# A change to a kernel

A Trainium2 kernel in raw Bass. Each change is traced through the code before it is run; then its result is given, and at the end why.

## The inputs

From the reference program:

~~~python
kernel_name = 'mk_perceiver_d1_seqx_r2_7116a6'
~~~

The reference program's inputs, by name, type and shape:

~~~text
x: float32 [1, 512, 512]
ctx_1024: float32 [1, 8192, 512]
L0_xattn_gamma_x: float32 [512]
L0_xattn_beta_x: float32 [512]
L0_xattn_gamma_l: float32 [512]
L0_xattn_beta_l: float32 [512]
L0_xattn_Wq: float32 [512, 512]
L0_xattn_Wkv: float32 [512, 1024]
L0_xattn_Wo: float32 [512, 512]
L0_attn_Wq: float32 [8, 512, 512]
L0_attn_bq: float32 [8, 512]
L0_attn_Wk: float32 [8, 512, 512]
L0_attn_bk: float32 [8, 512]
L0_attn_Wv: float32 [8, 512, 512]
L0_attn_bv: float32 [8, 512]
L0_attn_Wo: float32 [8, 512, 512]
L0_attn_bo: float32 [8, 512]
L0_attn_ln1_s: float32 [8, 512]
L0_attn_ln1_b: float32 [8, 512]
L0_attn_Wf1: float32 [8, 512, 2048]
L0_attn_bf1: float32 [8, 2048]
L0_attn_Wf2: float32 [8, 2048, 512]
L0_attn_bf2: float32 [8, 512]
L0_attn_ln2_s: float32 [8, 512]
L0_attn_ln2_b: float32 [8, 512]
L0_ffn_controller: float32 [512, 16, 4]
L0_ffn_f1: float32 [512, 16, 4, 64]
L0_ffn_f2: float32 [16, 4, 64, 512]
L0_ffn_bias: float32 [16, 4, 64]
~~~

## The kernel

This version passes the check below. Parts that the changes do not touch are left out, as marked.

~~~python
from contextlib import ExitStack
import numpy as np
import concourse.bass as bass
from concourse import mybir
F32 = mybir.dt.float32
F16 = mybir.dt.float16
BF16 = mybir.dt.bfloat16
ALU = mybir.AluOpType
ACT = mybir.ActivationFunctionType
AX_X = mybir.AxisListType.X
P = 128
TOK = 512
D = 512
TT = TOK // P
# ... lines 15 to 20 left out
KB = CTX_BLOCKS + TOK // BLK
# ... lines 22 to 26 left out
F2, KQVO, F1 = 0, 4, 8
# ... lines 28 to 46 left out
def product3(pe, out, lhs, rhs, first, last, **kw):
# ... lines 48 to 50 left out
    return pe.matmul(out, ll, rh, start=False, stop=last, **kw)
def latents_phase(k):
    nc = k.nc
    sems = []
    with ExitStack() as ctx:
# ... lines 56 to 60 left out
        wkv = slots(k.wt_hi, 4, 4, F32, 2 * D)
        wkv_g = slots(k.wt_hi, 8, 4, F32, 2 * D)
        wkv_hi = slots(k.wt_lo, 4, 2, F16, 2 * D)
# ... lines 64 to 77 left out
        tp = [ctx.enter_context(nc.psum_tensor(f"tp{i}", [P, TOK], F32)) for i in range(2)]
# ... lines 79 to 91 left out
        with nc.Block() as block:
# ... lines 93 to 132 left out
            def _(dve):
                v = nc.vector
                def norm(n, src, dst, eps):
# ... lines 136 to 147 left out
                    for t in range(TT):
                        v.tensor_scalar(dst[:, t, :], src[:, t, :], mv[:, t, 0:1], rstd[:, t:t + 1],
# ... lines 150 to 273 left out
def context_phase(k):
    nc = k.nc
    with ExitStack() as ctx:
# ... lines 277 to 310 left out
        hi_pieces, lo_pieces = (w[:].rearrange("p a c n -> p (a c) n") for w in (k.wt_hi, k.wt_lo))
# ... lines 312 to 633 left out
def attention_phase(k):
# ... lines 635 to 637 left out
    CUT = [1024 - P] * (PAIRS - 1) + [TOK]
    FIRST_PIECE = KB - PIECES
    TURN = KB - 2
    with ExitStack() as ctx:
# ... lines 642 to 650 left out
        sums = [rows(k.h_lo, 8, 4), slots(k.wt_lo, 0, 1, F32, 2 * TOK)[:, 0]]
        rmax = sb("rmax", [P, UNITS], F32)
        rneg = sb("rneg", [P, UNITS], F32)
        zero = sb("zero", [P, P], F16)
        o_sum, o_raw = (slots(w, 1, 2, F32, D) for w in (k.wt_hi, k.wt_lo))
# ... lines 656 to 658 left out
        pv = pb("pv", [P, TOK], F32)
        side = pb("side", [P, TOK], F32)
# ... lines 661 to 672 left out
        hi_pieces, lo_pieces, staged_pieces = (w[:].rearrange("p a c n -> p (a c) n") for w in (k.wt_hi, k.wt_lo, k.stage))
# ... lines 674 to 683 left out
        with nc.Block() as block:
# ... lines 685 to 750 left out
            def _(dve):
# ... lines 752 to 765 left out
                def row_sum(p, b, j):
                    step = p * STEPS + SUB * b + j
                    mine = slice(CUT[p], 2 * TOK)
# ... lines 769 to 785 left out
                def out_scale(p, half, total, raw):
                    part = slice(half * TOK // 2, (half + 1) * TOK // 2)
# ... lines 788 to 800 left out
                for p in range(PAIRS):
                    if p >= 2:
                        dve.wait_ge(sums_ready, p - 1)
                    v.memset(sums[p % 2][:, CUT[p]:2 * TOK], 0.0).then_inc(dve_cleared, 1)
# ... lines 805 to 832 left out
            def _(act):
# ... lines 834 to 852 left out
                def weight_high(p, b):
                    n = b - FIRST_PIECE
                    a.activation(hi_pieces[:, bass.ds(4 * XWO + n, 1), :],
                                 staged_pieces[:, bass.ds(n, 1), :], ACT.Copy).then_inc(w_hi, 1)
# ... lines 857 to 867 left out
                for p in range(PAIRS):
# ... lines 869 to 875 left out
                    if p == PAIRS - 1:
                        for b in range(2, KB):
# ... lines 878 to 883 left out
                            if b >= FIRST_PIECE:
                                weight_high(p, b)
# ... lines 886 to 896 left out
            def _(pe):
# ... lines 898 to 913 left out
                def scores(p, b, i, j):
# ... lines 915 to 919 left out
                    for s in range(2):
                        out, cols = sc[j % 2][:, s * TOK:(s + 1) * TOK], slice(j * P, (j + 1) * P)
# ... lines 922 to 924 left out
                def weigh(p, b, i, j, last):
# ... lines 926 to 930 left out
                    for s in range(2):
                        rows = slice(s * HD, (s + 1) * HD)
                        m = t_.matmul(pv[rows, :], vb[slot][:, j, rows], probs[j][:, s * TOK:(s + 1) * TOK],
                                      start=False, stop=last)
# ... lines 935 to 945 left out
                def row_sums(p):
# ... lines 947 to 949 left out
                    for s in range(2):
                        m = t_.matmul(side[s * HD:(s + 1) * HD, :], k.ones[:, 0:HD],
                                      sums[p % 2][:, s * TOK:(s + 1) * TOK], start=True, stop=True)
                    m.then_inc(sums_ready, 1)
                def block_steps(p, b, i=0):
                    last = isinstance(i, int) and b == KB - 1
                    for j in range(0, SUB, 2):
                        for n in range(2):
                            if j + 2 < SUB:
                                scores(p, b, i, j + 2 + n)
                            elif not last:
# ... lines 961 to 970 left out
                        for n in range(2):
                            weigh(p, b, i, j + n, last and j + n == SUB - 1)
# ... lines 973 to 990 left out
                def project(t, c):
                    toks = slice(t * P, (t + 1) * P)
                    product3(t_, sc[t // 2][:, t % 2 * TOK:(t % 2 + 1) * TOK], (k.o_hi[:, c, toks], k.o_lo[:, c, toks]),
                             (k.wt_hi[:, XWO, c, :], k.wt_lo[:, XWO, c, :]), c == 0, False)
# ... lines 995 to 1009 left out
HALF = TOK // 2
# ... lines 1011 to 1015 left out
VALUE_PARTS = [(at, slice(0, TOK)) for at in range(CH - 1)] + [(CH - 1, slice(0, HALF)), (CH - 1, slice(HALF, TOK))]
# ... lines 1017 to 1020 left out
def layers_phase(k):
    nc = k.nc
    with ExitStack() as ctx:
# ... lines 1024 to 1029 left out
        wt_hi, wt_lo = k.wt_hi, k.wt_lo
        stage = [k.stage[:, n] for n in range(STAGES)]
        xt_hi, xt_lo = k.xt_hi, k.xt_lo
        h_hi = sb("h_hi", [P, FT, TOK], F16)
# ... lines 1034 to 1038 left out
        val_hi = h_lo[:, 0:4, :].bitcast(F16)
# ... lines 1040 to 1099 left out
        def source(l, c):
            if c < KQVO:
                w = k.wf2[l, c * D:(c + 1) * D, :]
            elif is_last(l):
                w = k.ef1[:, (c - KQVO) * D:(c - KQVO + 1) * D]
            elif c < F1:
                w = (k.wk, k.wq_l, k.wv, k.wo)[c - KQVO][l + 1]
# ... lines 1107 to 1110 left out
        with nc.Block() as block:
            @block.sync
            def _(sp):
# ... lines 1114 to 1117 left out
                def broadcast(dst, vecs, l, done):
                    for n, b in enumerate(vecs):
                        sp.dma_start(dst[:, n, :], b[l].unsqueeze(0).to_broadcast([P, D])).then_inc(done, 16)
# ... lines 1121 to 1146 left out
            def _(pool):
# ... lines 1148 to 1156 left out
                def body(l):
                    def f2_low(c):
                        for n in range(4):
                            pool.wait_ge(w_hi, 32 + 48 * l + 4 * c + n + 1)
                            g.tensor_tensor(wt_lo[:, c, n, :], stage[stage_of(c)][:, n, :], wt_hi[:, c, n, :],
# ... lines 1162 to 1177 left out
            def _(dve):
                v = nc.vector
                def weight_low(done, slot, st, n):
                    dve.wait_ge(w_hi, done)
                    v.tensor_tensor(wt_lo[:, slot, n, :], stage[st][:, n, :], wt_hi[:, slot, n, :],
# ... lines 1183 to 1269 left out
                def body(l):
                    last = is_last(l)
                    m0 = TT + 2 * TT * l
                    dve.wait_ge(cur_done, l + 1)
                    def elu1(i, dst, **kw):
# ... lines 1275 to 1278 left out
                        v.scalar_tensor_tensor(out=dst[:, at, :], in0=flat(group_bank[i]),
# ... lines 1280 to 1352 left out
                    for quarter in range(8):
# ... lines 1354 to 1358 left out
                        for n in range(2):
                            piece = 2 * quarter + n
                            weight_low(32 + 48 * l + 16 + piece + 1, KQVO + piece // 4, stage_of(KQVO + piece // 4), piece % 4)
                    dve.wait_ge(bc_ff_in, 48 * l + 48)
                    for t in range(TT):
# ... lines 1364 to 1367 left out
                        if t and last:
# ... lines 1369 to 1373 left out
                        if t == 1 and not last:
# ... lines 1375 to 1378 left out
                        if last:
# ... lines 1380 to 1386 left out
            def _(act):
                a = nc.scalar
                def weight_high(slot, st, n):
                    a.activation(wt_hi[:, slot, n, :], stage[st][:, n, :], ACT.Copy).then_inc(w_hi, 1)
# ... lines 1391 to 1404 left out
                def body(l):
                    last = is_last(l)
                    m0 = TT + 2 * TT * l
                    def chunk_piece(c, n):
                        if n == 0:
                            act.wait_ge(staged[stage_of(c)], 64 * l + 16 * (c // STAGES + 1))
                        weight_high(c, stage_of(c), n)
# ... lines 1412 to 1464 left out
                    def hidden(j):
# ... lines 1466 to 1471 left out
                        if j % 4 == 3:
# ... lines 1473 to 1476 left out
                            for n in range(2):
# ... lines 1478 to 1480 left out
                                chunk_piece(KQVO + piece // 4, piece % 4)
# ... lines 1482 to 1489 left out
                    for t in range(TT):
# ... lines 1491 to 1494 left out
                        if t and last:
# ... lines 1496 to 1499 left out
            def _(pe):
# ... lines 1501 to 1508 left out
                for t in range(TT):
                    rows = slice(t * P, (t + 1) * P)
                    c = PAIRS - 1
                    product3(t_, mm[t][:], (k.o_hi[:, c, rows], k.o_lo[:, c, rows]),
                             (wt_hi[:, XWO, c, :], wt_lo[:, XWO, c, :]), False, True).then_inc(projected, 1)
                pe.wait_ge(vec_in, 64)
                pe.wait_ge(zeroed, 1)
                t_.transpose(tok[0][:, 0:P], vec_rows[:, 0, :], k.ident[:])
                t_.transpose(tok[1][:, 0:P], vec_rows[:, 1, :], k.ident[:]).then_inc(cols_ready, 1)
                for t in range(TT - 1):
                    transposes(t, t)
                def body(l):
                    last = is_last(l)
                    m0 = TT + 2 * TT * l
                    def project(out, chunk, at, first, count, ready=None):
                        toks, cols_ = slice(first * P, (first + count) * P), slice(at * P, (at + 1) * P)
                        base = first % 2 if chunk >= F1 else first
                        out = flat(out)[:, base * P:(base + count) * P]
                        for c in range(CH):
                            x = product3(t_, out, (wt_hi[:, chunk, c, cols_], wt_lo[:, chunk, c, cols_]),
                                         (xt_hi[:, c, toks], xt_lo[:, c, toks]), c == 0, c == CH - 1)
                        if ready is not None:
                            x.then_inc(ready, 1)
                    pe.wait_ge(w_lo_dve, 32 * l + 16)
                    pe.wait_ge(xt_lo_done, m0 - 1)
                    pe.wait_ge(f1_gelu, 32 * l + 4)
                    for at in range(CH):
                        if at == CH - 1:
                            transposes(m0 - 1, TT - 1)
                        project(group_bank[at], KQVO + K_, at, 0, TT - 1)
                    pe.wait_ge(xt_lo_done, m0)
                    for at in range(CH):
                        project(group_bank[at], KQVO + K_, at, TT - 1, 1, proj_ready)
                    pe.wait_ge(tok_biased, 2 * TT * l + 2)
                    for i in range(CH, GROUPS_LAYER):
                        if i >= CH + 3:
                            used = i - CH - 2 if i < GROUPS_LAYER - 1 else 2 * CH
                            pe.wait_ge(proj_used, GROUPS_LAYER * l + used)
                        project(group_bank[i], KQVO + i // CH, i % CH, 0, TT, proj_ready)
                    def attention_out(t, c):
                        rows = slice(t * P, (t + 1) * P)
                        x = product3(t_, attn_out[t], (val_hi[:, c, rows], val_lo[:, c, rows]),
                                     (wt_hi[:, KQVO + 3, c, :], wt_lo[:, KQVO + 3, c, :]), c == 0, c == CH - 1)
                        if c == CH - 1:
                            x.then_inc(tok_ready, 1)
                    for t, c in ((0, 0), (0, 1), (0, 2), (1, 0), (0, 3), (1, 1), (1, 2), (1, 3)):
                        pe.wait_ge(val_lo_done, PARTS * l + c + 1)
                        attention_out(t, c)
                    pe.wait_ge(tok_biased, 2 * TT * l + 2)
                    pe.wait_ge(val_lo_done, PARTS * l + PARTS)
                    for c in range(CH):
                        attention_out(2, c)
                    for c in range(2):
                        attention_out(3, c)
                    transposes(m0 + 0, 0)
                    for c in range(2, CH):
                        attention_out(3, c)
                    pe.wait_ge(w_lo_dve, 32 * l + 32)
                    pe.wait_ge(proj_used, GROUPS_LAYER * l + GROUPS_LAYER)
                    pe.wait_ge(xt_lo_done, m0 + 1)
                    for f in range(4):
                        if f == 2:
                            transposes(m0 + 1, 1)
                        project(mm[f], F1, f, 0, 1)
                    pe.wait_ge(xt_lo_done, m0 + 2)
                    for f in range(4):
                        project(mm[f], F1, f, 1, 1, f1_ready)
                    for j in range(4, 32):
                        half, f = j // FT, j % FT
                        if j == SECOND_TILES[0]:
                            transposes(m0 + 2, 2)
                        if j == SECOND_TILES[1]:
                            transposes(m0 + 3, 3)
                        if j == FT:
                            pe.wait_ge(xt_lo_done, m0 + 4)
                        pe.wait_ge(f1_gelu, 32 * l + j + 1)
                        project(mm[j % 4], F1 + f // 4, f % 4, 2 * half, 2, f1_ready)
                    pe.wait_ge(w_lo_pool, 16 * l + 16)
                    for t in range(TT):
                        rows = slice(t * P, (t + 1) * P)
# ... lines 1589 to 1595 stand in the diff
                                         f == 0, f == FT - 1)
                        x.then_inc(tok_ready, 1)
                over_layers(pe, body)
NE, ES, ESZ = 16, 4, 64
EX = NE * ES
GROUPS = TOK // NE
TILE_GROUPS = P // NE
EP = EX // 2
QUADS = EX * GROUPS // P
C_GROUP, C_HALF, C_TIE, C_COLS = 0, 8, 72, 88
def expert_phase(k):
    nc = k.nc
    LATE = TT - 1
    EARLY_TOK = LATE * P
    BLOCKS_OF_PAIRS = EP // 8
    with ExitStack() as ctx:
        def sb(name, shape, dt):
            return ctx.enter_context(nc.sbuf_tensor(name, shape, dt))
        def sem(name):
            return ctx.enter_context(nc.semaphore(name))
        def pb(name, shape, dt):
            return ctx.enter_context(nc.psum_tensor(name, shape, dt))
        wt_hi, wt_lo, f = k.wt_hi, k.wt_lo, k.res
        stage = [k.stage[:, n] for n in range(2)]
        cst, ctl = k.cst, k.ctl
        ctl_hi = sb("ctl_hi", [P, CH, EX], F16)
        ctl_lo = sb("ctl_lo", [P, CH, EX], BF16)
        bias_cols = sb("bias_cols", [P, EP], F32)
        f_hi, f_lo = k.f_hi, k.f_lo
        ft_hi, ft_lo = k.xt_hi, k.xt_lo
        stats = sb("e_stats", [P, 6], F32)
        mv = sb("e_mv", [P, 2], F32)
        var_eps = sb("e_var_eps", [P, 1], F32)
        rstd = sb("e_rstd", [P, 1], F32)
        logits = k.stage[0:EX, 2, 2]
        top = sb("top", [EX, GROUPS], F32)
        pick_t = sb("pick_t", [EX, TOK], F16)
        pick = sb("pick", [P, TT, EX], F16)
        spread = sb("spread", [P, TT, QUADS, 2, 2, 2, 2 * TILE_GROUPS], F16)
# ... lines 1635 to 1641 stand in the diff
        it_hi = [f_hi[:, n, :] for n in range(2)]
        it_lo = [f_lo[:, n, :] for n in range(2)]
# ... lines 1644 to 1649 stand in the diff
            return t[:].rearrange("p (e s g) -> p e s g", s=2, g=TILE_GROUPS)
        staged = [sem(f"e_staged{n}") for n in range(2)]
        stats_done, mv_done, var_done, rstd_done, normed = (sem(n) for n in (
            "e_stats_done", "e_mv_done", "e_var_done", "e_rstd_done", "e_normed"))
        ctl_hi_done, ctl_lo_done, cleared, bias_ready, bias_done = (sem(n) for n in (
            "ctl_hi_done", "ctl_lo_done", "e_cleared", "bias_ready", "bias_done"))
        fr_hi_done, fr_lo_done, tp_ready, ft_hi_done, ft_lo_done = (sem(n) for n in (
            "fr_hi_done", "fr_lo_done", "e_tp_ready", "ft_hi_done", "ft_lo_done"))
        logits_ready, logits_done, top_done, pick_done, pick_ready, picks_done, spread_done = (sem(n) for n in (
            "logits_ready", "logits_done", "top_done", "pick_done", "pick_ready", "picks_done", "spread_done"))
        sel_ready, sel_hi_done, sel_lo_done = (sem(n) for n in ("sel_ready", "sel_hi_done", "sel_lo_done"))
        inner_ready, inner_biased, inner_relu, in_hi_done, in_lo_done = (sem(n) for n in (
            "inner_ready", "inner_biased", "inner_relu", "in_hi_done", "in_lo_done"))
        back_ready, back_done, inter_ready, it_hi_done, it_lo_done, out_ready, out_added, stored = (sem(n) for n in (
            "back_ready", "back_done", "inter_ready", "it_hi_done", "it_lo_done", "out_ready", "out_added", "e_stored"))
        given = sem("given")
        w_hi, w_lo = sem("e_w_hi"), sem("e_w_lo")
        def slot(m):
            return F2 + m if m < 4 else KQVO + m - 4
        def tokens(part):
            return slice(0, EARLY_TOK) if part == 0 else slice(EARLY_TOK, TOK)
        with nc.Block() as block:
            @block.sync
            def _(sp):
                for m in range(2):
                    sp.sem_inc(staged[m], 16)
                for m in range(2, 8):
                    sp.wait_ge(w_lo, 4 * (m - 1))
                    rows = k.ef2[m * D:(m + 1) * D, :].rearrange("(c p) n -> p c n", p=P)
                    sp.dma_start(stage[m % 2], rows).then_inc(staged[m % 2], 16)
                out_v = k.out.rearrange("(t p) d -> p t d", p=P)
                for t in range(TT):
                    sp.wait_ge(out_added, t + 1)
                    sp.dma_start(out_v[:, t, :], k.x_sb[:, t, :]).then_inc(stored, 16)
                sp.wait_ge(stored, 16 * TT)
            @block.gpsimd
            def _(pool):
                g = nc.gpsimd
                def clear(t):
                    g.memset(spread[:, t, :, 1 - t // 2], 0.0).then_inc(cleared, 1)
                    g.memset(spread[:, t, :, t // 2, :, 1 - t % 2], 0.0).then_inc(cleared, 1)
                def weight_low(m):
                    pool.wait_ge(staged[m % 2], 16 * (m // 2 + 1))
                    for n in range(4):
                        pool.wait_ge(w_hi, 4 * m + n + 1)
                        g.tensor_tensor(wt_lo[:, slot(m), n, :], stage[m % 2][:, n, :], wt_hi[:, slot(m), n, :],
                                        ALU.subtract).then_inc(w_lo, 1)
                def spread_tile(t):
                    pool.wait_ge(picks_done, 1 if t < LATE else 2)
                    chosen = pick[:, t, :].rearrange("p (q h s) -> p q h s", h=2, s=2)
                    for h in range(2):
                        g.tensor_tensor(spread[:, t, :, t // 2, h, t % 2].rearrange("p q (s g) -> p q s g", s=2),
                                        chosen[:, :, h].unsqueeze(3).to_broadcast([P, QUADS, 2, TILE_GROUPS]),
                                        cst[:, C_GROUP:C_GROUP + TILE_GROUPS].unsqueeze(1).unsqueeze(1)
                                        .to_broadcast([P, QUADS, 2, TILE_GROUPS]),
                                        ALU.mult).then_inc(spread_done, 1)
                pool.wait_ge(var_done, 1)
                g.tensor_tensor(rstd[:], var_eps[:], k.neg_half[:, 0:1], ALU.pow).then_inc(rstd_done, 1)
                pool.wait_ge(rstd_done, 1)
                clear(0)
                for t in range(TT):
                    spread_tile(t)
                for t in range(1, TT):
                    clear(t)
                for m in range(8):
                    weight_low(m)
            @block.vector
            def _(dve):
                v = nc.vector
                v.bn_stats(stats[:], k.x_sb[:, LATE, :]).then_inc(stats_done, 1)
                dve.wait_ge(stats_done, 1)
                v.bn_aggr(mv[:], stats[:]).then_inc(mv_done, 1)
                dve.wait_ge(mv_done, 1)
                v.tensor_scalar(var_eps[:], mv[:, 1:2], EPS_OUTER, None, ALU.add).then_inc(var_done, 1)
                dve.wait_ge(ctl_hi_done, 1)
                v.tensor_tensor(ctl_lo[:], ctl[:], ctl_hi[:], ALU.subtract).then_inc(ctl_lo_done, 1)
                dve.wait_ge(rstd_done, 1)
                v.tensor_scalar(f[:, LATE, :], k.x_sb[:, LATE, :], mv[:, 0:1], rstd[:, 0:1],
                                ALU.subtract, ALU.mult).then_inc(normed, 1)
                dve.wait_ge(bias_ready, 1)
                v.tensor_copy(bias_cols[:], bias_bank[:, 0:EP]).then_inc(bias_done, 1)
                def picks(part):
                    toks = tokens(part)
                    groups = slice(toks.start // NE, toks.stop // NE)
                    count = groups.stop - groups.start
                    dve.wait_ge(logits_ready, part + 1)
                    grouped = logits[:, toks].rearrange("e (g t) -> e g t", t=NE)
                    v.tensor_tensor(grouped, logit_bank[0:EX, toks].rearrange("e (g t) -> e g t", t=NE),
                                    cst[0:EX, C_TIE:C_TIE + NE].unsqueeze(1).to_broadcast([EX, count, NE]),
                                    ALU.add).then_inc(logits_done, 1)
                    dve.wait_ge(logits_done, part + 1)
                    v.tensor_reduce(top[:, groups], grouped, AX_X, ALU.max).then_inc(top_done, 1)
                    dve.wait_ge(top_done, part + 1)
                    v.tensor_tensor(pick_t[:, toks].rearrange("e (g t) -> e g t", t=NE), grouped,
                                    top[:, groups].unsqueeze(2).to_broadcast([EX, count, NE]), ALU.is_equal)\
                        .then_inc(pick_done, 1)
                picks(0)
                dve.wait_ge(ft_hi_done, 1)
                v.tensor_tensor(ft_lo[:, :, tokens(1)], tp_bank[:].rearrange("p (c n) -> p c n", c=CH),
                                ft_hi[:, :, tokens(1)], ALU.subtract).then_inc(ft_lo_done, 1)
                dve.wait_ge(fr_hi_done, 1)
                v.tensor_tensor(f_lo[:, LATE, :], f[:, LATE, :], f_hi[:, LATE, :], ALU.subtract).then_inc(fr_lo_done, 1)
                picks(1)
                for n in range(TT * CH):
                    t, c = n // CH, n % CH
                    dve.wait_ge(sel_hi_done, n + 1)
                    v.tensor_tensor(sel_lo[:, c, :, t, :, :], packed(work[n % 4]),
                                    sel_hi[:, c, :, t, :, :], ALU.subtract).then_inc(sel_lo_done, 1)
                for b in range(BLOCKS_OF_PAIRS):
                    dve.wait_ge(inner_ready, 8 * (b + 1))
                    if b >= 2:
                        dve.wait_ge(in_lo_done, b - 1)
                        dve.wait_ge(in_hi_done, b - 1)
                    v.tensor_tensor(inner[b % 2], work[2 + b % 2][:].rearrange("p (a n) -> p a n", a=8),
                                    bias_cols[:, 8 * b:8 * b + 8].unsqueeze(2).to_broadcast([P, 8, 2 * GROUPS]),
                                    ALU.add).then_inc(inner_biased, 1)
                    dve.wait_ge(inner_biased, b + 1)
                    v.scalar_tensor_tensor(out=inner[b % 2], in0=inner[b % 2], scalar=0.0,
                                           in1=cst[:, C_HALF:C_HALF + 2 * GROUPS].unsqueeze(1).to_broadcast([P, 8, 2 * GROUPS]),
                                           op0=ALU.max, op1=ALU.mult).then_inc(inner_relu, 1)
                    dve.wait_ge(in_hi_done, b + 1)
                    v.tensor_tensor(in_lo[:, 8 * b:8 * b + 8, :], inner[b % 2], in_hi[:, 8 * b:8 * b + 8, :],
                                    ALU.subtract).then_inc(in_lo_done, 1)
                for q in range(QUADS):
                    dve.wait_ge(it_hi_done, q + 1)
                    v.tensor_tensor(it_lo[q % 2], work[q % 2][:], it_hi[q % 2], ALU.subtract).then_inc(it_lo_done, 1)
                for t in range(TT):
                    dve.wait_ge(out_ready, 1)
                    v.tensor_tensor(k.x_sb[:, t, :], k.x_sb[:, t, :], outs[t][:], ALU.add).then_inc(out_added, 1)
            @block.scalar
            def _(act):
                a = nc.scalar
                def weight_high(m):
                    act.wait_ge(staged[m % 2], 16 * (m // 2 + 1))
                    if m >= 4:
                        act.wait_ge(inner_ready, 4 * (m - 3))
                    for n in range(4):
                        a.activation(wt_hi[:, slot(m), n, :], stage[m % 2][:, n, :], ACT.Copy).then_inc(w_hi, 1)
                def pick_copy(part):
                    act.wait_ge(pick_ready, part + 1)
                    tiles = slice(0, LATE) if part == 0 else slice(LATE, TT)
                    a.activation(pick[:, tiles, :], pick_bank[:].bitcast(F16)[:, tiles.start * EX:tiles.stop * EX]
                                 .rearrange("p (t e) -> p t e", e=EX), ACT.Copy).then_inc(picks_done, 1)
# ... lines 1793 to 1802 stand in the diff
                weight_high(0)
                act.wait_ge(tp_ready, 1)
                a.activation(ft_hi[:, :, tokens(1)], tp_bank[:].rearrange("p (c n) -> p c n", c=CH), ACT.Copy)\
                    .then_inc(ft_hi_done, 1)
                a.activation(f_hi[:, LATE, :], f[:, LATE, :], ACT.Copy).then_inc(fr_hi_done, 1)
                pick_copy(0)
                for n in range(TT * CH):
                    t, c = n // CH, n % CH
                    act.wait_ge(sel_ready, n + 1)
                    a.activation(sel_hi[:, c, :, t, :, :], packed(work[n % 4]), ACT.Copy).then_inc(sel_hi_done, 1)
                    if n == CH - 1:
                        pick_copy(1)
# ... lines 1815 to 1833 stand in the diff
                def logits_of(part):
                    for c in range(CH):
                        x = product3(t_, logit_bank[0:EX, tokens(part)], (ctl_hi[:, c, :], ctl_lo[:, c, :]),
                                     (ft_hi[:, c, tokens(part)], ft_lo[:, c, tokens(part)]), c == 0, c == CH - 1)
                    x.then_inc(logits_ready, 1)
                def pick_transposes(part):
                    pe.wait_ge(pick_done, part + 1)
                    banks = pick_bank[:].bitcast(F16)
                    for t in range(LATE) if part == 0 else (LATE,):
                        x = t_.transpose(banks[:, t * EX:(t + 1) * EX], pick_t[:, t * P:(t + 1) * P], k.ident16[0:EX, 0:EX])
                    x.then_inc(pick_ready, 1)
                def select(t):
                    pe.wait_ge(spread_done, 2 * t + 2)
                    if t == LATE:
                        pe.wait_ge(fr_lo_done, 1)
                    for c in range(CH):
                        n = CH * t + c
                        if n >= 4:
                            pe.wait_ge(sel_lo_done, n - 3)
                        rhs = spread[:, t, :, t // 2, :, t % 2]
                        out = work[n % 4][:].rearrange("p (q h n) -> p q h n", q=QUADS, h=2)
                        t_.matmul(out, f_hi[:, t, c * P:(c + 1) * P], rhs, start=True, stop=False)
                        t_.matmul(out, f_lo[:, t, c * P:(c + 1) * P], rhs, start=False, stop=True).then_inc(sel_ready, 1)
# ... lines 1857 to 1865 stand in the diff
                            x = t_.transpose(out[:, h * TOK + t * P:h * TOK + (t + 1) * P],
                                             spread[:, t, q].rearrange("p a h b n -> p (a h b n)"), k.ident16[:])
                    x.then_inc(back_ready, 1)
                pe.wait_ge(k.c_in, 48)
                t_.transpose(bias_bank[:, 0:EP], k.bias_rows[:], k.ident[0:EP, 0:EP]).then_inc(bias_ready, 1)
                pe.wait_ge(ctl_lo_done, 1)
                logits_of(0)
                pe.wait_ge(normed, 1)
                for c in range(CH):
                    x = t_.transpose(tp_bank[:, c * P:(c + 1) * P], f[:, LATE, c * P:(c + 1) * P], k.ident[:])
                x.then_inc(tp_ready, 1)
                pick_transposes(0)
                pe.wait_ge(ft_lo_done, 1)
                logits_of(1)
                select(0)
                pick_transposes(1)
                for t in range(1, TT):
                    select(t)
                pe.wait_ge(sel_lo_done, TT * CH)
                for b in range(BLOCKS_OF_PAIRS):
                    if b >= 2:
# ... lines 1887 to 1893 stand in the diff
                            x = product3(t_, out, (wt_hi[:, KQVO + q // 4, c, cols_], wt_lo[:, KQVO + q // 4, c, cols_]),
                                         (sel_hi[:, c, q].rearrange("p t s g -> p (t s g)"),
# ... lines 1896 to 1903 stand in the diff
                    if q % 2 == 0:
                        pe.wait_ge(w_lo, 4 * (q // 2 + 1))
                    if q >= 2:
                        pe.wait_ge(it_lo_done, q - 1)
                    for half in range(2):
                        pair = 2 * q + half
                        m, n = slot(pair // 4), pair % 4
                        for a in range(2):
                            rows, cols_ = slice(64 * a + 32 * half, 64 * a + 32 * half + 32), slice(32 * a, 32 * a + 32)
                            x = product3(t_, work[q % 2][rows, :], (in_hi[:, pair, cols_], in_lo[:, pair, cols_]),
                                         (wt_hi[:, m, n, :], wt_lo[:, m, n, :]), True, True,
# ... lines 1915 to 1920 stand in the diff
                            for a in range(2):
                                t = 2 * a + turn
                                rows = slice(64 * a, 64 * a + 64)
                                x = t_.matmul(outs[t][:], back(q)[rows, t * P:(t + 1) * P], it[rows, :],
# ... lines 1925 to 1931 stand in the diff
                    if q:
                        give_back(q - 1)
def perceiver_kernel(nc, args, out):
    k = Kernel()
    k.nc = nc
    k.out = out.rearrange("a t d -> (a t) d")
    k.x = args["x"].rearrange("a t d -> (a t) d")
    k.ctx = args["ctx_1024"].rearrange("a t d -> (a t) d")
    k.rope = args["rope"]
    k.gamma_x, k.beta_x = args["L0_xattn_gamma_x"], args["L0_xattn_beta_x"]
    k.gamma_l, k.beta_l = args["L0_xattn_gamma_l"], args["L0_xattn_beta_l"]
    k.wq, k.wkv, k.xwo = args["L0_xattn_Wq"], args["L0_xattn_Wkv"], args["L0_xattn_Wo"]
    a = {n.removeprefix("L0_attn_"): v for n, v in args.items() if n.startswith("L0_attn_")}
    k.wq_l, k.bq, k.wk, k.bk, k.wv, k.bv, k.wo, k.bo = (a[n] for n in ("Wq", "bq", "Wk", "bk", "Wv", "bv", "Wo", "bo"))
    k.ln1_s, k.ln1_b, k.ln2_s, k.ln2_b = (a[n] for n in ("ln1_s", "ln1_b", "ln2_s", "ln2_b"))
    k.wf1, k.bf1, k.wf2, k.bf2 = (a[n] for n in ("Wf1", "bf1", "Wf2", "bf2"))
    k.ef1 = args["L0_ffn_f1"].rearrange("d e s f -> d (e s f)")
    k.ef2 = args["L0_ffn_f2"].rearrange("e s f d -> (e s f) d")
    k.ebias = args["L0_ffn_bias"].rearrange("e s f -> (e s f)").rearrange("(q n) -> q n", n=P)
    k.controller = args["L0_ffn_controller"].rearrange("d e s -> d (e s)")
    k.expert_consts = args["expert_consts"]
    k.keys = nc.dram_tensor("keys", (PAIRS // 2 * KB, 4, 2, HD, BLK), F16, kind="Internal").ap()
    k.values = nc.dram_tensor("values", (BLOCKS, P, SUB, P), F32, kind="Internal").ap()
    keys_v = k.keys.rearrange("(g b) h l (s f) n -> l b g s h f n", b=KB, s=2)
    values_v = k.values.rearrange("(a b) p t c -> b p a t c", a=PAIRS)
    k.k_store = lambda hl, b, tile: keys_v[hl, b, tile // 2, tile % 2]
    k.v_store = lambda b: values_v[b]
    k.heads = lambda p, b: k.keys[p // 2 * KB + b, 2 * (p % 2):2 * (p % 2) + 2]
    def load_k(sp, p, b, n):
        sp.dma_start(k.ka[n], k.heads(p, b).rearrange("h l r n -> (l r) h n")).then_inc(k.k_loaded[n], 16)
        sp.dma_start(k.kh[n][0:HD], k.heads(p, b)[:, 0].rearrange("h r n -> r h n")).then_inc(k.k_loaded[n], 16)
    k.load_k = load_k
    k.first_weights = lambda c: ((k.xwo, k.wk[0], k.wq_l[0], k.wv[0], k.wo[0])[c] if c < 5
                                 else k.wf1[0, :, (c - 5) * D:(c - 4) * D])
    with ExitStack() as ctx:
        def sb(name, shape, dt):
            return ctx.enter_context(nc.sbuf_tensor(name, shape, dt))
        k.x_sb = sb("x_sb", [P, TT, D], F32)
        k.ident = sb("ident", [P, P], F32)
        k.ident16 = sb("ident16", [P, P], F16)
        k.ones = sb("ones", [P, P], F32)
        k.neg_half = sb("neg_half", [P, 16], F32)
        k.res = sb("res", [P, TT, D], F32)
        k.wt_hi = sb("wt_hi", [P, CHUNKS, 4, D], F16)
        k.wt_lo = sb("wt_lo", [P, CHUNKS, 4, D], BF16)
        k.stage = sb("stage", [P, STAGES, 4, D], F32)
        k.xt_hi, k.f_hi = (sb(n, [P, CH, TOK], F16) for n in ("xt_hi", "f_hi"))
        k.xt_lo, k.f_lo = (sb(n, [P, CH, TOK], BF16) for n in ("xt_lo", "f_lo"))
        k.cst = sb("cst", [P, C_COLS], F32)
        k.ctl = sb("ctl", [P, CH, EX], F32)
        k.bias_rows = sb("bias_rows", [EP, P], F32)
        k.c_in = ctx.enter_context(nc.semaphore("e_c_in"))
        with nc.sbuf_tensor("h_lo", [P, FT, TOK], BF16) as k.h_lo, ExitStack() as banks, ExitStack() as xattn:
            def xsb(name, shape, dt):
                return xattn.enter_context(nc.sbuf_tensor(name, shape, dt))
            k.o_hi, k.o_lo = k.h_lo[:, 0:PAIRS].bitcast(F16), k.h_lo[:, PAIRS:2 * PAIRS]
            k.q_hi = xsb("q_hi", [P, 2 * PAIRS, TOK], F16)
            k.q_lo = xsb("q_lo", [HD + 1, 2 * PAIRS, TOK], F16)
            k.wg_hi, k.wg_lo = slots(k.wt_hi, 0, 2, F16, 2 * D), slots(k.wt_lo, 0, 2, BF16, 2 * D)
            k.kt = [k.wt_hi[:, 4 - 2 * u:6 - 2 * u] for u in range(2)]
            k.bias_cols = xsb("kv_bias_cols", [P, 2 * CH], F32)
            k.ka = [k.res[:, n].bitcast(F16).rearrange("p (s n) -> p s n", s=2) for n in range(2)]
            k.kh = [k.res[:, 2 + n].bitcast(F16).rearrange("p (s n) -> p s n", s=2) for n in range(2)]
            k.stored = [xattn.enter_context(nc.semaphore(f"c_stored{n}")) for n in range(2)]
            k.k_loaded = [xattn.enter_context(nc.semaphore(f"k_loaded{n}")) for n in range(2)]
            k.km = [xsb(f"km{n}", [P, BLK], F16) for n in range(4)]
            k.pmax = xsb("pmax", [P, UNITS, MAX_COLS], F32)
            k.kv_bias = slots(k.wt_lo, 8, 1, F32, 2 * D)[:, 0]
            latents_phase(k)
            context_phase(k)
            k.scores = [banks.enter_context(nc.psum_tensor(f"scores{n}", [P, 2 * TOK], F32)) for n in range(2)]
            attention_phase(k)
            xattn.close()
            layers_phase(k)
        expert_phase(k)
_INS = ["x", "ctx_1024", "L0_xattn_gamma_x", "L0_xattn_beta_x", "L0_xattn_gamma_l", "L0_xattn_beta_l",
        "L0_xattn_Wq", "L0_xattn_Wkv", "L0_xattn_Wo",
        "L0_attn_Wq", "L0_attn_bq", "L0_attn_Wk", "L0_attn_bk", "L0_attn_Wv", "L0_attn_bv", "L0_attn_Wo",
        "L0_attn_bo", "L0_attn_ln1_s", "L0_attn_ln1_b", "L0_attn_Wf1", "L0_attn_bf1", "L0_attn_Wf2",
        "L0_attn_bf2", "L0_attn_ln2_s", "L0_attn_ln2_b",
# ... lines 2012 to 2029 left out
def kernel(**inputs):
# ... lines 2031 to 2042 left out
    out = nc.dram_tensor("out_0", (1, TOK, D), _mybir.dt.float32, kind="ExternalOutput").ap()
# ... lines 2044 to 2046 left out
~~~

## The check

Each version is built for the chip and then run in the instruction-level simulator with its race detector on. The run must end, and the outputs must be finite and agree with the reference within bounds. A version can fail by a data race, a semaphore race, a deadlock, NaN or inf, wrong values, a read of memory that it has not written, or a refusal by the build. The simulator fills memory that was never written with NaN and refuses most reads of bytes that still belong to an earlier tile. The race detector takes semaphore waits and drains, with what follows from them, as order. Queue order serves between TensorE's matmuls and transposes, except in the row-tile case below; on another engine it does not order a compute instruction's write after an earlier compute instruction's read, whatever the distance. It also counts as data races, when nothing orders them, two engines on one PSUM bank and 32-partition quadrant, reads included; two matmuls from different row tiles of one tiling mode into one bank and quadrant; and two Pool instructions in which different Q7 cores both read or both write the same 16 partitions, the cores being counted from each operand's start partition. A wait on an engine's compute instruction covers its earlier compute instructions. Most reads of SBUF or PSUM bytes last written under another tensor's name are refused, padding included.

## Change 1, to the kernel above

~~~diff
--- before.py
+++ after.py
@@ -1589,7 +1589,7 @@
                         pe.wait_ge(tok_biased, 2 * TT * l + TT + t + 1)
                         pe.wait_ge(h_lo_done, 8 * l + (4 if t < 2 else 8))
                         for f in range(FT):
-                            if f == 10 and t:
+                            if f == (13 if last else 10) and t:
                                 transposes(m0 + TT + t - 1, t - 1, stream_event(t - 1) if last else None)
                             x = product3(t_, tok[t % 2][:], (h_hi[:, f, rows], h_lo[:, f, rows]),
                                          (wt_hi[:, F2 + f // 4, f % 4, :], wt_lo[:, F2 + f // 4, f % 4, :]),
@@ -1635,7 +1635,7 @@
         sel_hi = sb("sel_hi", [P, CH, EP, TT, 2, TILE_GROUPS], F16)
         sel_lo = sb("sel_lo", [P, CH, EP, TT, 2, TILE_GROUPS], BF16)
         back_early = f[:].rearrange("p t d -> p (t d)").bitcast(F16).rearrange("p (q t) -> p q t", t=TOK)
-        back_late = sel_hi[:, 0:2].rearrange("p c e t s g -> p (c e t s g)").rearrange("p (q t) -> p q t", t=TOK)
+        back_late = wt_hi[:, KQVO + 4:KQVO + 6].rearrange("p a c n -> p (a c) n")
         inner = [k.stage[:, 2, n].rearrange("p (a n) -> p a n", a=8) for n in range(2)]
         in_hi = ft_hi[:].rearrange("p c n -> p (c n)").rearrange("p (a n) -> p a n", a=EP)
         in_lo = ft_lo[:].rearrange("p c n -> p (c n)").rearrange("p (a n) -> p a n", a=EP)
@@ -1644,6 +1644,7 @@
         work = [pb(f"e_work{n}", [P, D], F32) for n in range(4)]
         outs = [pb(f"e_out{n}", [P, D], F32) for n in range(TT)]
         logit_bank, pick_bank, bias_bank, tp_bank = outs
+        back_bank = [work[n % 2] for n in range(QUADS // 4)] + outs
         def back(q):
             return back_early[:, q, :] if q < QUADS // 2 else back_late[:, q - QUADS // 2, :]
         def packed(t):
@@ -1793,10 +1794,10 @@
                 def back_copy(n):
                     act.wait_ge(back_ready, n + 1)
                     if n == QUADS // 4:
-                        act.wait_ge(inner_ready, EP)
+                        act.wait_ge(inner_ready, EP - 8)
                     dst = back_early if n < QUADS // 4 else back_late
                     at = 2 * n % (QUADS // 2)
-                    a.activation(dst[:, at:at + 2, :], work[n % 2][:].bitcast(F16).rearrange("p (q t) -> p q t", q=2),
+                    a.activation(dst[:, at:at + 2, :], back_bank[n][:].bitcast(F16).rearrange("p (q t) -> p q t", q=2),
                                  ACT.Copy).then_inc(back_done, 1)
                 act.wait_ge(k.c_in, 48)
                 a.activation(ctl_hi[:], ctl[:], ACT.Copy).then_inc(ctl_hi_done, 1)
@@ -1815,19 +1816,22 @@
                 weight_high(1)
                 for b in range(BLOCKS_OF_PAIRS):
                     back_copy(b)
+                    if b == BLOCKS_OF_PAIRS - 1:
+                        back_copy(b + 1)
+                        back_copy(b + 2)
                     act.wait_ge(inner_relu, b + 1)
                     a.activation(in_hi[:, 8 * b:8 * b + 8, :], inner[b % 2], ACT.Copy).then_inc(in_hi_done, 1)
-                    if b >= 2:
-                        weight_high(b)
-                for n in range(QUADS // 4, QUADS // 2):
+                    if b >= 1:
+                        weight_high(b + 1)
+                for n in range(QUADS // 4 + 2, QUADS // 2):
                     back_copy(n)
                 for q in range(QUADS):
                     act.wait_ge(inter_ready, q + 1)
                     if q >= 2:
                         act.wait_ge(given, q - 1)
                     a.activation(it_hi[q % 2], work[q % 2][:], ACT.Copy).then_inc(it_hi_done, 1)
-                    if q % 2 == 0 and q < 8:
-                        weight_high(4 + q // 2)
+                    if q % 2 == 0 and q < 6:
+                        weight_high(5 + q // 2)
             @block.tensor
             def _(pe):
                 t_ = nc.tensor
@@ -1857,9 +1861,14 @@
                 def back_transposes(n):
                     if n == 0:
                         pe.wait_ge(cleared, 2 * TT)
-                    if n >= 2:
+                    if 2 <= n < QUADS // 4:
                         pe.wait_ge(back_done, n - 1)
-                    out = work[n % 2][:].bitcast(F16)
+                    if n == QUADS // 4:
+                        pe.wait_ge(picks_done, 2)
+                        pe.wait_ge(ft_lo_done, 1)
+                        pe.wait_ge(bias_done, 1)
+                        pe.wait_ge(logits_done, 2)
+                    out = back_bank[n][:].bitcast(F16)
                     for h in range(2):
                         for t in range(TT):
                             q = 2 * n + h
@@ -1887,7 +1896,8 @@
                         pe.wait_ge(inner_biased, b - 1)
                     for q in range(8 * b, 8 * b + 8):
                         if q % 8 == 4:
-                            back_transposes(b)
+                            for n in ((0,), (1,), (2, 3, 4), (5, 6, 7))[b]:
+                                back_transposes(n)
                         out = work[2 + b % 2][:, (q % 8) * 2 * GROUPS:(q % 8 + 1) * 2 * GROUPS]
                         cols_ = slice((q % 4) * P, (q % 4 + 1) * P)
                         for c in range(CH):
@@ -1896,8 +1906,6 @@
                                           sel_lo[:, c, q].rearrange("p t s g -> p (t s g)")),
                                          c == 0, c == CH - 1)
                         x.then_inc(inner_ready, 1)
-                for n in range(QUADS // 4, QUADS // 2):
-                    back_transposes(n)
                 def expert_out(q):
                     if q % 4 == 0:
                         pe.wait_ge(in_lo_done, q // 4 + 1)
@@ -1915,6 +1923,7 @@
                                          tile_position=(0, rows.start))
                     x.then_inc(inter_ready, 1)
                 def give_back(q):
+                    pe.wait_ge(back_done, q // 2 + 1)
                     pe.wait_ge(it_lo_done, q + 1)
                     for part, it in enumerate((it_hi[q % 2], it_lo[q % 2])):
                         for turn in range(2):
@@ -1925,7 +1934,7 @@
                                               start=q == 0 and part == 0,
                                               stop=q == QUADS - 1 and part == 1)
                     x.then_inc(out_ready if q == QUADS - 1 else given, 1)
-                pe.wait_ge(back_done, QUADS // 2)
+                pe.wait_ge(back_done, QUADS // 4)
                 for q in range(QUADS + 1):
                     if q < QUADS:
                         expert_out(q)
~~~

### Trace

1. Hunks in order.
 - Layers PE: in the last layer the mid-group `transposes` moves from f = 10 to f = 13.
 - `back_late` moves from `sel_hi[:, 0:2]` to `wt_hi` slots 8 and 9.
 - New list `back_bank`: work0, work1, work0, work1, outs0 to outs3.
 - `back_copy`: the n = 4 wait on `inner_ready` drops from EP = 32 to 24; the source is now `back_bank[n]`.
 - Act loop: `back_copy(4)` and `back_copy(5)` at b = 3; `weight_high(b + 1)` from b = 1; copies 6 and 7 after the loop; `weight_high(5 + q // 2)` at q = 0, 2, 4.
 - `back_transposes`: `back_done` wait only for n = 2, 3; four waits at n = 4; output into `back_bank[n]`.
 - PE loop: blocks carry n = (0), (1), (2,3,4), (5,6,7); the tail loop goes.
 - `give_back`: new wait `back_done` >= q // 2 + 1. The wait before the final loop drops from 8 to 4.

2. Constants. EX = 64, EP = 32, GROUPS = 32, QUADS = 64*32/128 = 16, BLOCKS_OF_PAIRS = 4. `back_bank` has 4 + 4 = 8 entries, for n = 0 to 7. FT = 16 follows from `F2 + f // 4` over slots 0 to 3, so f = 13 exists and the transposes are still issued for t = 1, 2, 3.

3. Layers hunk: can the delay cause a cycle? Between f = 10 and f = 13 stand only `product3` calls, with no wait in the printed loop. Products 10 to 12 depend on nothing that the transposes feed, and the transposes keep their place before the end of tile t. The body of `transposes` is left out, but its arguments are unchanged. No new dependence is visible.

4. Shape of `back_late`. `wt_hi[:, 8:10]` is [P, 2, 4, 512] F16, rearranged to [P, 8, 512]. `back_late[:, q - 8, :]` is [P, 512], the shape that `back(q)[rows, t * P:(t + 1) * P]` needs. Copies n = 4 to 7 write at = 0, 2, 4, 6: all eight rows. Writer and reader both go through `wt_hi`, so the name is the same.

5. Does anything live occupy slots 8 and 9? In the last layer `source` loads ef1 for c >= 4, and the inner product reads `wt_hi[:, KQVO + q // 4, ...]`. For q = 16 to 23 this is slots 8 and 9, so they are live until block 2 ends. `back_copy(4)` waits `inner_ready` >= EP - 8 = 24, which q = 23's last matmul raises. Queue order on TensorE puts the earlier reads under that count. Block 3 reads slots 10 and 11. Expert weights go to `slot(m)`: 0 to 3, then 4 to 7. No overlap, and copies 5 to 7 follow the same wait on Act.

6. The moved weights. Act now issues m = 0, 1, then b = 1: 2, b = 2: 3, b = 3: 4, then 5, 6, 7. Each occurs once, in order, so `w_hi` counts still match Pool's `4 * m + n + 1`. For m = 4, `inner_ready` >= 4 covers q = 0 to 3, the readers of slot 4; m = 5, 6, 7 wait for 8, 12, 16. Stage reuse: SP reloads at `w_lo` >= 4 * (m - 1), so m = 4 waits 12, which `weight_low(2)` reaches from w_hi = 12. That chain depends on nothing later on Act.

7. Transposes into work. n = 0 and 1 follow `sel_lo_done` = 16, so the select readers are finished. n = 2 waits `back_done` 1 (work0 read), n = 3 waits 2 (work1 read). The inner products use work2 and work3, different banks.

8. Transposes into outs at n = 4 to 7, which alias logit, pick, bias and tp banks. Earlier readers: `logit_bank` by DVE, twice, closed by `logits_done` 2; `pick_bank` by Act, closed by `picks_done` 2; `bias_bank` by DVE, closed by `bias_done`; `tp_bank` by Act and DVE, where `ft_lo_done` follows DVE's own wait on `ft_hi_done`. All four waits stand at n = 4 and precede n = 5 to 7 on the same queue. Eight 128-column F16 transposes fill 1024 elements, exactly 2048 bytes, on all 128 partitions, so every byte read by the copy is fresh. Aligned dense pairs land at their own addresses, as the Trainium skill's PSUM page states for 2-byte transposes.

9. Can `give_back(0)` overwrite outs before copies 4 to 7 read them? Its own wait is only `back_done` >= 1, and the preceding wait is only 4, so those do not protect copy 7. The next wait is `it_lo_done` >= q + 1 = 1. DVE raises it after `it_hi_done` >= 1, and Act issues `it_hi` for q = 0 after copies 6 and 7. A wait on an engine's compute instruction covers its earlier compute instructions, so all eight copies precede the first write to outs. The weak `back_done` numbers are therefore harmless. The same chain covers `back(q)` for q = 0 to 15.

10. Expert_out(0) and (1) write work0 and work1. The last readers there are copies 2 and 3, closed by `pe.wait_ge(back_done, QUADS // 4)` = 4. From q = 2 `it_lo_done` >= q - 1 governs reuse. Act may still read outs2 or outs3 meanwhile: different banks.

11. Accumulation state. The first `give_back` on each outs[t] has start true at q = 0, part 0, clearing the bank's bits after the transposes. The row tiles a = 0 and a = 1 write different t, hence different banks.

12. Deadlock walk. PE block 0 issues n = 0; Act copies it, DVE relus block 0 after `inner_ready` 8, Act writes in_hi. PE block 1 needs no wait and issues n = 1; Act copies 1, then in_hi 1, then `weight_high(2)`. PE block 2 waits `inner_biased` 1, then at q = 20 `back_done` 1 and 2, both available from Act blocks 0 and 1. The four n = 4 conditions lie before the select loop's end. PE goes on through q = 23, raising 24. Act block 2 copies n = 2, waits `inner_relu` 3, which needs `inner_ready` 24 and `in_hi_done` 1, then does `weight_high(3)`.

13. Last block. PE waits `inner_biased` 2, then at q = 28 issues n = 5, 6, 7 with no `back_done` wait and finishes q = 31. Act copies 3, 4, 5 need back_ready 4, 5, 6 and 24: all come without Act's in_hi 3. DVE block 3 then gets `inner_ready` 32 and `inner_relu` 4 follows. Act does `weight_high(4)`, copies 6 and 7, and starts the q loop. PE needs `back_done` 4, `in_lo_done` 1 and `w_lo` 4. For q = 10, `w_lo` 24 needs m = 5, issued after it_hi of q = 0. No cycle appears.

14. Removed waits: `back_done` 8 is replaced by the chain of step 9; `inner_ready` 32 by 24 because the destination changed, and `sel_hi` is no longer overwritten. The riskiest new access is the first `give_back` write into outs0 to outs3, closed by `pe.wait_ge(it_lo_done, q + 1)`; next is the write of slots 8 and 9, closed by the 24. No fault was found; the forecast is that the version will pass.

Verdict before the run: it passes the check (chance of passing: 91 in 100).

### Result

The version passed the check. It also gave the right result on a Trainium2 chip.

## Why change 1 passed

A near version failed with a data race:

~~~text
PsumBankConflict: PSUM bank conflict (core 0): Activation READ(e_work1) and the earlier PE WRITE(e_work1) both use PSUM bank 1, partitions 0-31, and nothing orders them: the earlier instruction is PE instruction #11867 and engine Activation is only synchronized with PE instructions through #11811.
Prior Instruction I-12182 :  PE Matmult out=[dt.float16@e_work1_set+896:[[1024, 128], [1, 128]]] in=[dt.float16@ident16_set:[[128, 128], [1, 128]], dt.float16@spread_set+7040:[[8192, 128], [1, 128]]] start_tensor_calc=True stop_tensor_calc=True is_transpose=True tile_size=(128, 128) tile_position=(0, 0)  update:S[back_ready]++1
[cut]
~~~

From that version to this one:

~~~diff
--- before.py
+++ after.py
@@ -1897,8 +1897,6 @@
                     for q in range(8 * b, 8 * b + 8):
                         if q % 8 == 4:
-                            back_transposes(b)
-                            if b >= 2:
-                                for n in range(2 * b, 2 * b + 2):
-                                    back_transposes(n)
+                            for n in ((0,), (1,), (2, 3, 4), (5, 6, 7))[b]:
+                                back_transposes(n)
                         out = work[2 + b % 2][:, (q % 8) * 2 * GROUPS:(q % 8 + 1) * 2 * GROUPS]
                         cols_ = slice((q % 4) * P, (q % 4 + 1) * P)
~~~

The rule comes from the code. `x.then_inc(back_ready, 1)` counts transposes in issue order, while `act.wait_ge(back_ready, n + 1)` names a copy by index, so the two agree only if PE issues n = 0 to 7 in ascending order. `for n in ((0,), (1,), (2, 3, 4), (5, 6, 7))[b]` does that.

The near version issued `back_transposes(b)` and then `range(2 * b, 2 * b + 2)` from block 2, which gives 0, 1, 2, 4, 5, 3, 6, 7. The fourth increment came from n = 4, so `back_copy(3)` could read `work[1]` before n = 3 had written it.

The message fits. The write at `e_work1_set+896` is h = 1, t = 3, and `spread_set+7040` is t = 3, q = 7, hence n = 3. The reader is likely `back_copy(3)`, since copy 1 comes earlier. Activation is ordered through #11811, 56 PE instructions before #11867. That equals q = 24 to 27 (48 matmuls at three per product, inferred since the body of `product3` is partly left out) plus eight transposes. The ordering is thus likely q = 23's last product, reached through `inner_relu`.

The Trainium skill's PSUM page confirms that a TensorE write and a ScalarE read of one bank and quadrant collide on the chip. The near version on a chip: not run.

The trace in hindsight. The forecast was right. Steps 12 and 13 came closest to the deciding point: they walk blocks 0 to 3 and give "copies 3, 4, 5 need back_ready 4, 5, 6", but the need for ascending issue was never put as a question.

The other risks are soundly closed: slots 8 and 9 by `inner_ready` 24, the early readers of `outs` by the four waits at n = 4, and the first `give_back` by `it_lo_done` after Act's copies 6 and 7.

Step 3 rests on the left-out body of `transposes`. The pass settles that doubt for this version.

To carry over. When producers of one counting semaphore are moved or interleaved, write out their issue order and check that the k-th increment comes from the item that the consumer waiting for k will read.
